# A change to a kernel

A Trainium2 kernel in raw Bass. Each change is traced through the code before it is run; then its result is given, and at the end why.

## The inputs

From the reference program:

~~~python
kernel_name = 'mk_flamingo_gated_d4_seqx_r8_41e615'
~~~

The reference program's inputs, by name, type and shape:

~~~text
x: float32 [4, 256, 256]
ctx_1024: float32 [4, 256, 128]
fside_BxSx2_0: float32 [4, 256, 2]
fside_BxS2xS2_0: float32 [4, 256, 256]
g_xattn: float32 [4]
g_ffn: float32 [4]
L0_xattn_in_proj_w: float32 [256, 128]
L0_xattn_conv_w: float32 [256, 4]
L0_xattn_conv_b: float32 [256]
L0_xattn_x_proj_w: float32 [40, 256]
L0_xattn_dt_proj_w: float32 [256, 8]
L0_xattn_dt_proj_b: float32 [256]
L0_xattn_A_log: float32 [256, 16]
L0_xattn_D: float32 [256]
L0_ffn_A: float32 [8, 64, 256]
L0_ffn_B: float32 [8, 256, 64]
L0_ffn_Wr: float32 [8, 256]
L0_ffn_br: float32 [8]
L1_xattn_Wq: float32 [256, 2048]
L1_xattn_Wk: float32 [128, 2048]
L1_xattn_Wv: float32 [128, 2048]
L1_xattn_Wo: float32 [2048, 256]
L1_xattn_gq: float32 [128]
L1_xattn_gk: float32 [128]
L1_ffn_w_gate: float32 [1024, 256]
L1_ffn_w_up: float32 [1024, 256]
L1_ffn_w_down: float32 [256, 1024]
L2_xattn_Wq: float32 [256, 256]
L2_xattn_Wkv: float32 [128, 512]
L2_xattn_Wout: float32 [256, 256]
L2_xattn_bout: float32 [256]
L2_ffn_gate_w: float32 [8, 256]
L2_ffn_w_up: float32 [8, 1024, 256]
L2_ffn_w_down: float32 [8, 256, 512]
L3_ffn_gate_w: float32 [256, 768]
L3_ffn_up_w: float32 [256, 768]
L3_ffn_down_w: float32 [768, 256]
L3_ffn_gate_scale: float32 [768]
L3_ffn_up_scale: float32 [768]
L3_ffn_down_scale: float32 [256]
~~~

## The kernel

This version passes the check below. Parts that the changes do not touch are left out, as marked.

~~~python
from contextlib import ExitStack
import numpy as np
import concourse.bass as bass
from concourse import mybir
ALU = mybir.AluOpType
ACT = mybir.ActivationFunctionType
AX = mybir.AxisListType
F32 = mybir.dt.float32
BF16 = mybir.dt.bfloat16
F16 = mybir.dt.float16
P = 128
NB, SEQ, DM = 4, 256, 256
NT = NB * SEQ // P
# ... lines 14 to 25 left out
def await_count(engine, semaphore, value):
    if isinstance(value, int) and value <= 0:
        return
    engine.wait_ge(semaphore, value)
# ... lines 30 to 33 left out
        self.X = sb("X", [P, NT, DM])
# ... lines 35 to 44 left out
        self.bank = ctx.enter_context(nc.psum_tensor("bank", [P, 8, HALF], F32))
# ... lines 46 to 79 left out
class Stage:
    def __init__(self, core, name):
        self.core, self.nc, self.name = core, core.nc, name
# ... lines 83 to 97 left out
    def sem(self, name):
        self.core.semaphores.append(self.nc.alloc_semaphore(name=f"{self.name}_{name}"))
        return self.core.semaphores[-1]
# ... lines 101 to 135 left out
    def norm_bring(self, act):
        c = self.core
        for h in range(2):
            act.wait_ge(self.turned, 4 * (h + 1))
            for k in range(DC):
                act.copy(c.xnT[:, k, h * HALF:(h + 1) * HALF], c.bank[:, 2 * k + h, :]).then_inc(self.xnT_ready, 1)
# ... lines 142 to 153 left out
def stage_ssm(core):
# ... lines 155 to 161 left out
    with core.stage("ssm") as s:
# ... lines 163 to 192 left out
        S = {n: s.sem(n) for n in names}
        b_in = [s.sem(f"b_in{r}") for r in range(NROW)]
        bank = core.bank
# ... lines 196 to 199 left out
        with nc.Block() as block:
# ... lines 201 to 304 left out
            def _(act):
# ... lines 306 to 317 left out
                act.copy(w_xT[:, :], bank[0:DR, 4, 0:CC * P]).then_inc(S["w_xT_ready"], 1)
                act.wait_ge(S["chained"], 1)
                act.copy(w_c[:, :, :], bank[:, 5, :].rearrange("p (k n) -> p k n", k=CC)).then_inc(S["w_c_ready"], 1)
                input_of(0)
                act.wait_ge(S["s_s"], 16)
                act.copy(select[:, :], select_in[:, :]).then_inc(S["select_ready"], 1)
# ... lines 324 to 345 left out
                act.copy(two(x_rows[:, :]), bank[0:2 * NS, 4:6, :]).then_inc(S["rows_ready"], 1)
# ... lines 347 to 495 left out
def stage_lora_moe(core):
# ... lines 497 to 500 left out
    with core.stage("lora") as s:
# ... lines 502 to 518 left out
        core.vo_in = s.sem("vo_in")
# ... lines 520 to 522 left out
        h_done, masked, h_turned, hT_ready, out_done, added = (s.sem(n) for n in (
            "h_done", "masked", "h_turned", "hT_ready", "out_done", "added"))
        bank = core.bank
        lgp = bank[:, 4, 0:2 * P].rearrange("p (h j r) -> p j h r", h=2, j=4)[:, :, :, 0:NE]
        gate = core.gates[:, 4:5]
        with nc.Block() as block:
# ... lines 529 to 548 left out
            def _(pe):
# ... lines 550 to 572 left out
                def out(t):
                    pe.wait_ge(hT_ready, t + 1)
                    if t >= 2:
                        pe.wait_ge(added, t - 1)
# ... lines 577 to 579 left out
                    last.then_inc(out_done, 1)
# ... lines 581 to 599 left out
            def _(act):
# ... lines 601 to 613 left out
                act.copy(l_rows[:, :], bank[:, 7, 0:SEQ]).then_inc(l_brought, 1)
                act.wait_ge(shifted, 1)
                act.activation(e8[:, :, :], lg[:, :, :], ACT.Exp).then_inc(exps, 1)
                for t in range(NT):
                    act.wait_ge(h_turned, t + 1)
                    if t >= 2:
                        act.wait_ge(out_done, t - 1)
                    act.copy(hmT[:, t % 2, :, :], bank[:, 2 + t % 2, :]).then_inc(hT_ready, 1)
# ... lines 622 to 649 left out
            def _(dve):
# ... lines 651 to 671 left out
                def add(t):
                    dve.wait_ge(out_done, t + 1)
                    dve.scalar_tensor_tensor(core.X[:, t, :], bank[:, 5 + t % 2, 0:DM], gate, core.X[:, t, :],
                                             ALU.mult, ALU.add).then_inc(added, 1)
# ... lines 676 to 720 left out
def stage_attention_16(core):
    nc, d = core.nc, core.dram
    NH, HD = 16, 128
# ... lines 724 to 727 left out
    with core.stage("a16") as s:
# ... lines 729 to 752 left out
        names = ("backs", "wq_hi", "wq_split", "xn_hi", "xn_split", "c_hi", "c_split", "wk_split", "vo_topped", "vo_sum", "vo_step", "vo_scaled", "vo_hi_ready", "vo_split",
                 "gain_done", "k_done", "k_squared", "k_brought", "k_sums", "k_logs", "k_rows", "k_spread", "key_ready", "vo_done", "vo_ready",
                 "added", "q_done", "q_squared", "q_ready", "q_sums", "q_logs", "q_rows", "q_turned", "q_factors", "s_done", "top", "bias_ready",
                 "exp_done", "inv_ready", "p_ready", "p_turned", "hi_ready", "pT_ready", "mix_done", "mix_hi_ready", "mix_ready", "out_done", "rounded", "tern_done")
        S = {n: s.sem(n) for n in names}
        bank = core.bank
# ... lines 759 to 770 left out
        with nc.Block() as block:
# ... lines 772 to 785 left out
            def _(pe):
# ... lines 787 to 910 left out
                def out(n, m, j):
# ... lines 912 to 915 left out
                    if first and n == NH:
                        pe.wait_ge(S["added"], j + 1)
# ... lines 918 to 923 left out
                    last.then_inc(S["out_done"], 1)
# ... lines 925 to 978 left out
            def _(act):
                def bring_vo(g):
                    act.wait_ge(S["vo_done"], g + 1)
                    act.copy(wvo[:, 2 * g:2 * g + 2, :], bank[:, VO_BANK[g % 4], :].rearrange("p (k n) -> p k n", k=2)
# ... lines 983 to 1061 left out
                def mix_high(n, j):
                    i = 2 * n + j
                    act.wait_ge(S["mix_done"], i + 1)
                    await_count(act, S["out_done"], 2 * n + (j - 1))
# ... lines 1066 to 1148 left out
            def _(dve):
# ... lines 1150 to 1256 left out
                def mix_low(n, j):
                    i = 2 * n + j
                    dve.wait_ge(S["mix_hi_ready"], i + 1)
                    await_count(dve, S["out_done"], 2 * n + (j - 1))
                    dve.scalar_tensor_tensor(mix_half[:, 1, j, :], bank[:, 5, 0:SEQ], 1.0 / P_SCALE, mix_half[:, 0, j, :],
                                             ALU.mult, ALU.subtract).then_inc(S["mix_ready"], 1)
                def add(m, j):
                    dve.wait_ge(S["vo_step"], 9)
                    dve.wait_ge(S["out_done"], 2 * NH * (m + 1) - 1 + j)
                    for q in range(2):
                        t = 4 * m + 2 * j + q
                        last = dve.scalar_tensor_tensor(core.X[:, t, :], bank[:, j, q * DM:(q + 1) * DM], out_back[:, 0:1],
                                                        core.X[:, t, :], ALU.mult, ALU.add)
                    last.then_inc(S["added"], 1)
                def first_unit():
                    top(0, 0)
                    factor(0, 0)
                    scale_top(0, 0, 0)
                    top(0, 1)
                    scale_top(0, 0, 1)
                    scale_keys(PAIRS - 1, 0)
                    invert(0, 0)
                    scale_keys(PAIRS - 1, 1)
                    vo_low(2)
                    invert(0, 1)
                    for j in range(2, 4):
                        scale_keys(PAIRS - 1, j)
                    bring(0, 0)
                    query_low(2, 0)
                def unit(n, p, later=True):
                    top(n, 0)
                    factor(n, p)
                    scale_top(n, p, 0)
                    mix_low(n - 1, 0)
                    bring(n - 1, 1)
                    if isinstance(n, int) and n == NH + 1:
                        add(0, 1)
                    invert(n, 0)
                    top(n, 1)
                    scale_top(n, p, 1)
                    mix_low(n - 1, 1)
                    if isinstance(n, int) and n == 1:
                        vo_low(3)
                    invert(n, 1)
                    bring(n, 0)
                    if later:
                        query_low(n + 2, p)
                first_unit()
                unit(1, 1)
                with dve.Fori(1, NH // 2) as i:
                    for p in range(2):
                        unit(2 * i + p, p)
                unit(NH, 0)
                add(0, 0)
                unit(NH + 1, 1)
                with dve.Fori(NH // 2 + 1, NH - 1) as i:
                    for p in range(2):
                        unit(2 * i + p, p)
                unit(2 * NH - 2, 0, later=False)
                unit(2 * NH - 1, 1, later=False)
                mix_low(2 * NH - 1, 0)
                bring(2 * NH - 1, 1)
                mix_low(2 * NH - 1, 1)
                for j in range(2):
                    add(1, j)
def stage_bitnet(core):
    nc, d = core.nc, core.dram
    FF = 1024
    FC = FF // P
    QMAX = 128.0
    EPS = 1e-5
    NW = DC * FF
    with core.stage("bit") as s:
        tern, wback = core.tern, core.wback
        w_gate, w_up = (tern[i][:, :].rearrange("p (c f) -> p c f", c=DC) for i in range(2))
        w_down = tern[2][:, :].rearrange("p (c f) -> p c f", c=FC)
        hadamard = s.sb("hadamard", [P, 3, P])
        amax, qscale, back, gback, uback = (s.sb(n, [P, NT]) for n in ("amax", "qscale", "back", "gback", "uback"))
        shifted = s.sb("shifted", [P, 2, DM])
        xq = s.sb("xq", [P, NT, DM], BF16)
        xqT = s.sb("xqT", [P, DC, NTOK], BF16)
        silu, up = s.sb("silu", [P, 2, HALF]), s.sb("up", [P, 2, HALF])
        inter = s.sb("inter", [P, 2, HALF])
        interT = s.sb("interT", [P, 2, HALF])
        fly = s.sb("fly", [P, 2, FF])
        fly2 = s.sb("fly2", [P, HALF])
        amax2, qscale2, back2 = (s.sb(n, [P, NT]) for n in ("amax2", "qscale2", "back2"))
        out_scale = s.sb("out_scale", [P, 1])
        fq = s.sb("fq", [P, 2, FF], BF16)
        fqT = s.sb("fqT", [P, 2, FC, P], BF16)
        consts, step = s.sem("consts"), s.sem("step")
        xq_scaled, xq_shifted = s.sem("xq_scaled"), s.sem("xq_shifted")
        xq_ready, xq_turned, xqT_ready = (s.sem(n) for n in ("xq_ready", "xq_turned", "xqT_ready"))
        gate_up, silu_done, inter_ready, inter_turned, interT_ready = (s.sem(n) for n in (
            "gate_up", "silu_done", "inter_ready", "inter_turned", "interT_ready"))
        negated = s.sem("negated")
# ... lines 1353 to 1358 stand in the diff
        XQ_BANK = (5, 7)
        with nc.Block() as block:
            @block.sync
            def _(sp):
                for k in range(2):
                    sp.dma_start(hadamard[:, k, :], d["hadamard"]).then_inc(consts, 16)
            @block.tensor
            def _(pe):
                def turn_xq(t):
                    pe.wait_ge(xq_ready, t + 1)
                    await_count(pe, xqT_ready, t - 1)
                    for c in range(DC):
                        last = pe.transpose(half_bf(XQ_BANK[t % 2])[:, c * P:(c + 1) * P], xq[:, t, c * P:(c + 1) * P],
                                            core.identh[:, :])
                    last.then_inc(xq_turned, 1)
                def gate_and_up(n):
                    t, h = n // 2, n % 2
                    pe.wait_ge(xqT_ready, t + 1)
                    await_count(pe, silu_done, n)
                    await_count(pe, up_done, n)
                    for k, w in enumerate((w_gate, w_up)):
                        for c in range(DC):
                            last = pe.matmul(bank[:, k, :], xqT[:, c, t * P:(t + 1) * P],
                                             w[:, c, h * HALF:(h + 1) * HALF], start=c == 0, stop=c == DC - 1)
                    last.then_inc(gate_up, 1)
                def turn(n):
                    pe.wait_ge(inter_ready, n + 1)
                    if n >= 1:
                        pe.wait_ge(interT_ready, n)
                    for j in range(4):
                        last = pe.transpose(bank[:, 2, j * P:(j + 1) * P], inter[:, n % 2, j * P:(j + 1) * P],
                                            core.ident[:, :])
                    last.then_inc(inter_turned, 1)
                def transform(n):
                    t, h = n // 2, n % 2
                    pe.wait_ge(interT_ready, n + 1)
                    await_count(pe, h_read if h else h_copied, t)
                    for j in range(4):
                        last = pe.matmul(bank[:, 3 + h, j // 2 * 2 * P:(j // 2 + 1) * 2 * P],
                                         interT[:, n % 2, j * P:(j + 1) * P],
                                         hadamard[:, j % 2:j % 2 + 2, :].rearrange("p k n -> p (k n)"),
                                         start=j % 2 == 0, stop=j % 2 == 1)
                    last.then_inc(h_done, 1)
                def turn_fq(t):
                    pe.wait_ge(fq_ready, t + 1)
                    if t >= 1:
                        pe.wait_ge(fqT_ready, t)
                    for j in range(FC):
                        last = pe.transpose(half_bf(5)[:, j * P:(j + 1) * P], fq[:, t % 2, j * P:(j + 1) * P],
                                            core.identh[:, :])
# ... lines 1409 to 1417 stand in the diff
                turn_xq(1)
                gate_and_up(0)
                turn_xq(2)
                turn_xq(3)
                gate_and_up(1)
                pe.wait_ge(negated, 1)
                for n in range(2 * NT):
                    turn(n)
                    if n + 2 < 2 * NT:
                        gate_and_up(n + 2)
                    if n % 2 == 0 and n >= 6:
                        down(n // 2 - 3)
                    transform(n)
                    if n in (2, 3):
                        turn_xq(2 * n)
                        turn_xq(2 * n + 1)
                    if n % 2 == 1 and n >= 5:
                        turn_fq(n // 2 - 2)
                down(NT - 3)
                for t in (NT - 2, NT - 1):
                    turn_fq(t)
                    down(t)
            @block.scalar
            def _(act):
                s.norm_root(act)
                act.preload_act_table_set("silu_and_others")
                def bring_xq(t):
                    act.wait_ge(xq_turned, t + 1)
                    act.copy(xqT[:, :, t * P:(t + 1) * P], half_bf(XQ_BANK[t % 2])[:, 0:DC * P].rearrange("p (c n) -> p c n", c=DC)
                             ).then_inc(xqT_ready, 1)
                def silu_of(n):
                    act.wait_ge(gate_up, n + 1)
                    if n >= 2:
                        act.wait_ge(inter_ready, n - 1)
                    act.activation(silu[:, n % 2, :], bank[:, 0, :], ACT.Silu, scale=gback[:, n // 2:n // 2 + 1]
                                   ).then_inc(silu_done, 1)
                    act.activation(up[:, n % 2, :], bank[:, 1, :], ACT.Copy, scale=uback[:, n // 2:n // 2 + 1]
                                   ).then_inc(up_done, 1)
                def bring_half(t):
                    act.wait_ge(h_done, 2 * t + 1)
                    await_count(act, h_read, t)
                    act.copy(fly2[:, :], bank[:, 3, :]).then_inc(h_copied, 1)
                def bring(n):
                    act.wait_ge(inter_turned, n + 1)
                    if n >= 2:
                        act.wait_ge(h_done, n - 1)
                    act.copy(interT[:, n % 2, :], bank[:, 2, :]).then_inc(interT_ready, 1)
                def bring_fq(t):
                    act.wait_ge(fq_turned, t + 1)
                    if t >= 2:
                        act.wait_ge(out_done, t - 1)
                    act.copy(fqT[:, t % 2, :, :], half_bf(5)).then_inc(fqT_ready, 1)
                for t in range(2):
                    bring_xq(t)
                act.wait_ge(xq_scaled, 1)
                silu_of(0)
                for t in range(2, 4):
                    bring_xq(t)
                silu_of(1)
                act.wait_ge(xq_scaled, 2)
                for n in range(2 * NT):
                    if n % 2 == 1:
                        bring_half(n // 2)
                    bring(n)
                    if n + 2 < 2 * NT:
                        silu_of(n + 2)
                    if n in (2, 3):
                        bring_xq(2 * n)
                        bring_xq(2 * n + 1)
# ... lines 1487 to 1493 stand in the diff
                pool.tensor_scalar(hadamard[:, 2, :], hadamard[:, 1, :], -1.0, None, ALU.mult).then_inc(negated, 1)
                def inter_of(n):
                    pool.wait_ge(silu_done, n + 1)
                    pool.wait_ge(up_done, n + 1)
                    await_count(pool, inter_turned, n - 1)
                    pool.tensor_tensor(inter[:, n % 2, :], up[:, n % 2, :], silu[:, n % 2, :], ALU.mult).then_inc(inter_ready, 1)
                for n in range(2 * NT):
                    inter_of(n)
            @block.vector
            def _(dve):
                steps = [0]
                def chain(ins):
                    steps[0] += 1
                    ins.then_inc(step, 1)
                    dve.wait_ge(step, steps[0])
                halves = [range(h * NT // 2, (h + 1) * NT // 2) for h in range(2)]
                for tiles in halves:
                    for t in tiles:
                        dve.bn_stats(core.stats[:, t, :], core.X[:, t, :]).then_inc(s.stats_done, 1)
                    for t in tiles:
                        dve.wait_ge(s.stats_done, t + 1)
                        dve.bn_aggr(core.meanvar[:, t, :], core.stats[:, t, :]).then_inc(s.aggr_done, 1)
                def quantize(h, tiles):
                    cols = slice(tiles[0], tiles[-1] + 1)
                    dve.wait_ge(s.root_done, h + 1)
                    dve.reciprocal(core.rstd[:, cols], core.rstd[:, cols]).then_inc(s.rstd_done, 1)
                    dve.wait_ge(s.rstd_done, h + 1)
                    for t in tiles:
                        dve.tensor_scalar(core.xn[:, t, :], core.X[:, t, :], core.meanvar[:, t, 0:1], core.rstd[:, t:t + 1],
                                          ALU.subtract, ALU.mult).then_inc(s.xn_ready, 1)
                    dve.wait_ge(s.xn_ready, tiles[-1] + 1)
                    chain(dve.tensor_reduce(amax[:, cols], core.xn[:, cols, :], AX.X, ALU.max, apply_absolute_value=True))
                    chain(dve.tensor_scalar(amax[:, cols], amax[:, cols], EPS, None, ALU.max))
                    chain(dve.reciprocal(qscale[:, cols], amax[:, cols]))
                    chain(dve.tensor_scalar(qscale[:, cols], qscale[:, cols], QMAX, None, ALU.mult))
                    for t in tiles[0::2]:
                        for u in (t, t + 1):
                            dve.tensor_scalar(shifted[:, u % 2, :], core.xn[:, u, :], qscale[:, u:u + 1], ROUND,
                                              ALU.mult, ALU.add).then_inc(xq_shifted, 1)
                        if t == tiles[0]:
                            chain(dve.reciprocal(back[:, cols], qscale[:, cols]))
                        for u in (t, t + 1):
                            dve.wait_ge(xq_shifted, u + 1)
                            dve.tensor_scalar(xq[:, u, :], shifted[:, u % 2, :], ROUND, QMAX - 1, ALU.subtract, ALU.min
                                              ).then_inc(xq_ready, 1)
                        if t == tiles[0]:
                            chain(dve.tensor_scalar(gback[:, cols], back[:, cols], wback[:, 0:1], None, ALU.mult))
                            dve.tensor_scalar(uback[:, cols], back[:, cols], wback[:, 1:2], None, ALU.mult).then_inc(xq_scaled, 1)
                for h, tiles in enumerate(halves):
                    quantize(h, tiles)
                dve.wait_ge(xq_scaled, 2)
                chain(dve.tensor_scalar(out_scale[:, :], wback[:, 2:3], gate, 1.0 / 32, ALU.mult, ALU.mult))
                def butterflies(t):
                    dve.wait_ge(h_done, 2 * t + 2)
                    f0, f1 = fly[:, 0, :], fly[:, 1, :]
                    pair = lambda a, m: a.rearrange("p (a two b) -> p a two b", two=2, b=m * P)
                    dve.wait_ge(h_copied, t + 1)
                    chain(dve.tensor_tensor(fly[:, 0, 0:HALF], fly2[:, :], bank[:, 4, :], ALU.add))
                    dve.tensor_tensor(fly[:, 0, HALF:FF], fly2[:, :], bank[:, 4, :], ALU.subtract).then_inc(h_read, 1)
                    dve.wait_ge(h_read, t + 1)
                    pa, pb = pair(f0, 2), pair(f1, 2)
                    dve.tensor_tensor(pb[:, :, 0, :], pa[:, :, 0, :], pa[:, :, 1, :], ALU.add)
                    chain(dve.tensor_tensor(pb[:, :, 1, :], pa[:, :, 0, :], pa[:, :, 1, :], ALU.subtract))
                    col = slice(t, t + 1)
                    chain(dve.tensor_reduce(amax2[:, col], f1, AX.X, ALU.max, apply_absolute_value=True))
                    chain(dve.tensor_scalar(amax2[:, col], amax2[:, col], 1.0 / 128, EPS / 4, ALU.mult, ALU.max))
                    chain(dve.reciprocal(qscale2[:, col], amax2[:, col]))
                    chain(dve.tensor_scalar(f0, f1, qscale2[:, col], ROUND, ALU.mult, ALU.add))
                    if t >= 2:
                        dve.wait_ge(fq_turned, t - 1)
                    dve.tensor_scalar(fq[:, t % 2, :], f0, ROUND, QMAX - 1, ALU.subtract, ALU.min).then_inc(fq_ready, 1)
# ... lines 1565 to 1579 stand in the diff
    SCALE = float(HD) ** -0.5
    FREQS = (1.0, 0.01)
    PI = 3.1415925
    TURN_HI, TURN_LO = 6.28125, 2 * float(np.pi) - 6.28125
    EXPONENT = 0x7F800000
    TINY = 1e-30
    TOP = 2.0 ** 11
    XN_TOP = float(DM) ** 0.5
    SHIFT = 24
    SHIFT_ONE = 2.0 ** 13
    VW = HD + 1
    QUAD = 4
    ROWS = P // QUAD
    NQ = NH // QUAD
    NSTEP = NB * NQ
    AHEAD = 4
    NBLOCK = NSTEP // 2
    NSH = 4
    with core.stage("a32") as s:
        wq, wkv, wout = s.sb("wq", [P, DC, DM]), s.sb("wkv", [P, 2 * DM]), s.sb("wout", [P, DC, DM])
        later = core.wup[:, EARLY:, :].rearrange("p e n -> p (e n)")
        prob = later[:, 0:6 * 4 * SEQ].rearrange("p (f k n) -> p f k n", f=6, k=4)
        k_stack = later[:, 6 * 4 * SEQ:].bitcast(F16).rearrange("p (u n) -> p u n", u=NQ)
        later = core.wdn[:, EARLY:, :].rearrange("p e n -> p (e n)")
        q_stack = later[:, 0:NQ * NTOK // 2].bitcast(F16).rearrange("p (u n) -> p u n", u=NQ)
        ctxT = later[:, NQ * NTOK // 2:]
        bout = s.sb("bout", [P, DM])
        ident16 = s.sb("ident16", [P, P], F16)
        tall = s.sb("tall", [P, 4])
        bound, power, w_scale, exp_scale = s.sb("bound", [P, 2]), s.sb("power", [P, 2]), s.sb("w_scale", [P, 2]), s.sb("exp_scale", [P, 1])
        pos = s.sb("pos", [P, NT, 2])
        angle, turns, trig = (s.sb(n, [P, NT, 2, 4]) for n in ("angle", "turns", "trig"))
        cos8, sin8 = s.sb("cos8", [P, NT, 2, HD]), s.sb("sin8", [P, NT, 2, HD])
        straight, crossed = s.sb("straight", [P, 2, 2 * DM]), s.sb("crossed", [P, 2, 2 * DM])
        roped = s.sb("roped", [P, 2, 2 * DM])
        slots = s.sb("slots", [P, 2, 2, NH, ROWS], F16)
        values = s.sb("values", [P, NT, NH, VW])
        tops, shift = s.sb("tops", [P, 3, 2, 2 * QUAD]), s.sb("shift", [2 * QUAD, NSH, SEQ], F16)
        outT = s.sb("outT", [P, 2, SEQ])
        inverse, attn = s.sb("inverse", [P, 2, 2, QUAD]), s.sb("attn", [P, NT, DM])
        attnT = s.sb("attnT", [P, 2, DC, P])
        names = ("w_in", "pos_in", "step", "angles_ready", "trig_done", "tall_ready", "bounded", "ident16_ready",
                 "slots_clear", "values_one", "banks_clear", "qk_done", "values_done", "crossed_r", "roped_ready",
                 "hi_ready", "lo_ready", "v_ready", "turned32", "q_stacked", "k_stacked", "found", "top_done", "experts_in",
                 "top_turned", "shift_ready", "st_done", "exp_done", "av_done", "outT_ready", "quad_turned",
                 "inv_done", "attn_ready", "attn_turned", "attnT_ready", "out_done", "bias_added", "added")
        S = {n: s.sem(n) for n in names}
        placed = [s.sem(f"placed{k}") for k in range(NSH)]
        bank = core.bank
        half = lambda j: bank[:, j, :].bitcast(F16)
        gate = core.gates[:, 2:3]
        def turned_bank(n):
            return 6 if n == 0 else 7
        def find_banks(f, p):
            return 2 * ((2 * f + p + 1) % 3 if f < AHEAD else (4 * (f - AHEAD) + 2 * p + 1) % 3)
        def score_banks(f, p):
            return 2 * ((4 * f + 2 * p) % 3)
        with nc.Block() as block:
            @block.sync
            def _(sp):
                sp.dma_start(wkv[:, :], d["l2x_kv"]).then_inc(S["w_in"], 16)
                sp.dma_start(ctxT[:, :], d["ctxT"]).then_inc(S["w_in"], 16)
                sp.dma_start(pos[:, :, :], d["pos"].rearrange("(t p) k -> p t k", p=P)).then_inc(S["pos_in"], 16)
                for dst, n in ((wq, "l2x_q"), (wout, "l2x_out")):
                    sp.dma_start(dst[:, :, :], d[n].rearrange("(c p) n -> p c n", p=P)).then_inc(S["w_in"], 16)
                sp.dma_start(bout[:, :], d["l2x_bout"].partition_broadcast(P)).then_inc(S["w_in"], 16)
                for n in range(NBLOCK):
                    b, u = n // (NQ // 2), 2 * (n % (NQ // 2))
                    sp.wait_ge(S["shift_ready"], n + 1)
                    for k in range(2):
                        sp.dma_start(q_stack[SHIFT:P:ROWS, u + k, b * SEQ:(b + 1) * SEQ],
                                     shift[QUAD * k:QUAD * (k + 1), n % NSH, :]).then_inc(placed[n % NSH], 16)
                    if 2 <= n < 2 + EARLY:
                        load_expert(sp, core, n - 2).then_inc(S["experts_in"], 16)
                    elif 2 + EARLY <= n < 2 + 2 * EARLY:
                        load_expert_back(sp, core, n - 2 - EARLY).then_inc(S["experts_in"], 16)
                sp.wait_ge(S["experts_in"], 2 * EARLY * 16)
            @block.tensor
            def _(pe):
                s.norm_tensor(pe)
# ... lines 1660 to 1815 left out
                for t in range(NT):
# ... lines 1817 to 1819 left out
                    if t >= 2:
                        pe.wait_ge(S["added"], t - 1)
                    for c in range(DC):
                        last = pe.matmul(bank[:, 2 + t % 2, 0:DM], attnT[:, t % 2, c, :], wout[:, c, :], start=c == 0, stop=c == DC - 1)
                    last.then_inc(S["out_done"], 1)
            @block.scalar
            def _(act):
                s.norm_scalar(act)
                act.copy(ident16[:, :], core.ident[:, :]).then_inc(S["ident16_ready"], 1)
# ... lines 1829 to 1833 left out
                def bring_values(t):
                    act.wait_ge(S["values_done"], t + 1)
                    act.copy(values[:, t, :, 0:HD], bank[:, 3, 0:DM].rearrange("p (h d) -> p h d", d=HD)
                             ).then_inc(S["v_ready"], 1)
                def high(t):
# ... lines 1839 to 1841 left out
                    for k in range(2):
# ... lines 1843 to 1845 left out
                        last = act.copy(dst, src.unsqueeze(2).to_broadcast([P, NH, 2, HD]))
                    last.then_inc(S["hi_ready"], 1)
                def bring_q(t):
                    act.wait_ge(S["turned32"], t + 1)
                    act.copy(q_stack[:, :, t * P:(t + 1) * P], half(4 + 2 * (t % 2)).rearrange("p (u n) -> p u n", u=NQ)
# ... lines 1851 to 1867 left out
                def exps(f, p):
# ... lines 1869 to 1871 left out
                    at = score_banks(f, p)
                    act.activation(prob[:, 2 * (f % 3) + p, :, :], bank[:, at:at + 2, :].rearrange(
                        "p j (t n) -> p (j t) n", t=2), ACT.Exp, scale=exp_scale[:, 0:1]).then_inc(S["exp_done"], 1)
                def bring_quad(f):
# ... lines 1876 to 1878 left out
                    act.copy(outT[:, f % 2, :], bank[:, 6 + f % 2, 0:SEQ]).then_inc(S["outT_ready"], 1)
# ... lines 1880 to 1891 left out
                for t in range(NT):
                    act.wait_ge(S["attn_turned"], t + 1)
                    if t >= 2:
                        act.wait_ge(S["out_done"], t - 1)
                    act.copy(attnT[:, t % 2, :, :], bank[:, t % 2, 0:DM].rearrange("p (c n) -> p c n", c=DC)
                             ).then_inc(S["attnT_ready"], 1)
            @block.gpsimd
            def _(pool):
# ... lines 1900 to 1904 left out
                def low(t):
                    pool.wait_ge(S["hi_ready"], t + 1)
                    for k in range(2):
                        src = roped[:, t % 2, k * DM:(k + 1) * DM].rearrange("p (h d) -> p h d", d=HD)
                        at = 2 if k else 1
                        last = pool.tensor_tensor(slots[:, t % 2, k, :, at * HD:(at + 1) * HD], src, slots[:, t % 2, k, :, 0:HD],
# ... lines 1911 to 1929 left out
            def _(dve):
# ... lines 1931 to 1976 left out
                at = lambda a, e: a.rearrange("p (k h n two) -> p k h n two", k=2, two=2, n=HD // 2)[:, :, :, :, e]
                def rotate(t):
# ... lines 1979 to 1982 left out
                    for e in range(2):
                        last = dve.tensor_tensor(at(crossed[:, t % 2, :], e), at(bank[:, t % 3, :], 1 - e),
# ... lines 1985 to 1996 left out
                def top_pair(f, p):
# ... lines 1998 to 2001 left out
                    first, at = QUAD * (f % 2) + 2 * p, find_banks(f, p)
                    dve.tensor_reduce(tops[:, f // 2 % 3, :, first:first + 2].rearrange("p q h -> p h q"),
                                      bank[:, at:at + 2, :].rearrange("p h (q n) -> p h q n", q=2),
# ... lines 2005 to 2030 left out
                for t in range(NT):
                    dve.wait_ge(S["out_done"], t + 1)
                    dve.scalar_tensor_tensor(core.X[:, t, :], bank[:, 2 + t % 2, 0:DM], gate, core.X[:, t, :],
                                             ALU.mult, ALU.add).then_inc(S["added"], 1)
# ... lines 2035 to 2040 left out
def stage_moe(core):
    nc, d = core.nc, core.dram
    NE, FF = 8, 512
# ... lines 2044 to 2050 left out
    with core.stage("moe") as s:
# ... lines 2052 to 2058 left out
        before, ones_h = s.sb("before", [P, P], BF16), s.sb("ones_h", [P, P], BF16)
# ... lines 2060 to 2093 left out
        core.x_back = [s.sem(f"x_back{h}") for h in range(2)]
# ... lines 2095 to 2097 left out
        bank = core.bank
# ... lines 2099 to 2107 left out
        with nc.Block() as block:
# ... lines 2109 to 2230 left out
            def _(act):
# ... lines 2232 to 2237 left out
                act.copy(l_rows[:, :], bank[:, 7, 0:SEQ]).then_inc(l_brought, 1)
                act.wait_ge(shifted, 1)
                act.activation(e8[:, :, :], lg[:, :, :], ACT.Exp).then_inc(exps, 1)
                def bring_x(i):
# ... lines 2242 to 2244 left out
                    act.copy(xT[:, i % 2, :, :], bank[:, 5, 0:DM].rearrange("p (c n) -> p c n", c=DC)
# ... lines 2246 to 2251 left out
                def bring_a(i):
# ... lines 2253 to 2255 left out
                    act.copy(aT[:, i % 2, :, :], bank[:, 4, :].rearrange("p (c n) -> p c n", c=JC)).then_inc(aT_ready, 1)
# ... lines 2257 to 2441 left out
def stage_smooth_quant(core):
# ... lines 2443 to 2445 left out
    with core.stage("sq") as s:
# ... lines 2447 to 2469 left out
        both = lambda n: [s.sem(f"{n}{r}") for r in range(2)]
# ... lines 2471 to 2477 left out
        bank = core.bank
# ... lines 2479 to 2484 left out
        half_bf = lambda b: bank[:, b, :].bitcast(BF16)
        XB, WB = ((4, 5), (6,)), ((6, 7), (7,))
        with nc.Block() as block:
# ... lines 2488 to 2493 left out
            def _(pe):
# ... lines 2495 to 2500 left out
                def turn_ints(r, ints, dst, banks, h):
                    pe.wait_ge(ints[r], h + 1)
                    for c in range(CHUNKS[r]):
                        for t in range(NT // 2 * h, NT // 2 * (h + 1)):
                            last = pe.transpose(half_bf(banks[r][c])[:, t * P:(t + 1) * P],
# ... lines 2506 to 2518 left out
                def quantised(r):
                    C = CHUNKS[r]
# ... lines 2521 to 2544 left out
            def _(act):
# ... lines 2546 to 2555 left out
                def quantised(r):
# ... lines 2557 to 2563 left out
                    act.copy(xqT[r][:, :, :], half_bf_banks(XB[r])).then_inc(x_back[r], 1)
                    scale_row(r, 0)
                    act.wait_ge(w_turned[r], 1)
                    act.copy(wqT[r][:, 0, :], half_bf(WB[r][0])).then_inc(w_back[r], 1)
# ... lines 2568 to 2584 left out
            def _(dve):
# ... lines 2586 to 2603 left out
                def quantised(r):
                    C = CHUNKS[r]
# ... lines 2606 to 2610 left out
                    at = lambda k: slice((k % C) * NB + k // C, (k % C) * NB + k // C + 1)
                    for dst, values in ((diag_inv, inverse[r]), (diag, smooth[r])):
                        for h in range(C):
                            diagonals(dst, range(4 * h, 4 * h + 4), lambda k: values[:, at(k)]).then_inc(diag_s[r], 1)
# ... lines 2615 to 2627 left out
                    if C == 2:
                        dve.wait_ge(w_turned[r], 1)
                        dve.tensor_copy(wqT[r][:, 1, :], half_bf(WB[r][1])).then_inc(w_back[r], 1)
# ... lines 2631 to 2659 left out
def stage_fp8_ffn(core):
    nc, d = core.nc, core.dram
    FF = 768
    JC = FF // P
    with core.stage("fp8") as s:
# ... lines 2665 to 2672 left out
        gate_up, silu_done, fused, out_done, times, added = (s.sem(n) for n in (
            "gate_up", "silu_done", "fused", "out_done", "times", "added"))
        bank = core.bank
# ... lines 2676 to 2680 left out
        with nc.Block() as block:
            @block.tensor
            def _(pe):
# ... lines 2684 to 2697 left out
                for t in range(NT):
# ... lines 2699 to 2704 left out
                    if t % 2 == 1:
                        last.then_inc(out_done, 1)
            @block.scalar
            def _(act):
# ... lines 2709 to 2720 left out
                def high_part(n):
                    act.wait_ge(fused, n + 1)
                    act.copy(part_of(0, n), fuse[:, n % 2, :]).then_inc(f_hi, 1)
                silu_of(0)
                for n in range(2 * JC):
# ... lines 2726 to 2728 left out
                    if n >= 1:
                        act.wait_ge(f_rested, n)
                        act.copy(part_of(1, n - 1), f_rest[:, (n - 1) % 2, :]).then_inc(f_mid, 1)
                act.wait_ge(f_rested, 2 * JC)
                act.copy(part_of(1, 2 * JC - 1), f_rest[:, 1, :]).then_inc(f_mid, 1)
# ... lines 2734 to 2742 left out
            def _(dve):
# ... lines 2744 to 2764 left out
                for t in range(NT):
                    dve.wait_ge(out_done, t // 2 + 1)
                    if t >= 2:
                        dve.wait_ge(added, t - 1)
# ... lines 2769 to 2771 left out
                    dve.scalar_tensor_tensor(core.X[:, t, :], scaled[:, t % 2, :], gate, core.X[:, t, :],
                                             ALU.mult, ALU.add).then_inc(added, 1)
def build(nc, dram):
    with ExitStack() as ctx:
        core = Core(nc, ctx, dram)
# ... lines 2777 to 2839 left out
def _constants(np):
# ... lines 2841 to 2848 left out
    return {"row_of_ones": np.ones(32 * SEQ, bf16), "row_of_zeros": np.zeros(32 * SEQ, bf16),
            "ident": eye, "identh": eye.astype(bf16), "hadamard": h,
            "rank8": np.broadcast_to(np.arange(8, 0, -1, dtype=np.float32), (P, 8)).copy(),
# ... lines 2852 to 2868 left out
~~~

## The check

Each version is built for the chip and then run in the instruction-level simulator with its race detector on. The run must end, and the outputs must be finite and agree with the reference within bounds. A version can fail by a data race, a semaphore race, a deadlock, NaN or inf, wrong values, a read of memory that it has not written, or a refusal by the build. The simulator fills memory that was never written with NaN and refuses most reads of bytes that still belong to an earlier tile.

## Change 1, to the kernel above

~~~diff
--- before.py
+++ after.py
@@ -1353,6 +1353,7 @@
         up_done, h_copied = s.sem("up_done"), s.sem("h_copied")
         h_done, h_read, fq_ready, fq_turned, fqT_ready, out_done, added = (s.sem(n) for n in (
             "h_done", "h_read", "fq_ready", "fq_turned", "fqT_ready", "out_done", "added"))
+        last_half = s.sem("last_half")
         bank = core.bank
         gate = core.gates[:, 5:6]
         half_bf = lambda b: bank[:, b, :].bitcast(BF16)
@@ -1409,9 +1410,13 @@
                     last.then_inc(fq_turned, 1)
                 def down(t):
                     pe.wait_ge(fqT_ready, t + 1)
-                    await_count(pe, added, t)
+                    await_count(pe, added, t - 1)
+                    if t == 1:
+                        pe.wait_ge(xqT_ready, NT)
+                    if t == NT - 1:
+                        pe.wait_ge(last_half, 1)
                     for j in range(FC):
-                        last = pe.matmul(bank[:, 6, 0:DM], fqT[:, t % 2, j, :], w_down[:, j, :],
+                        last = pe.matmul(bank[:, 6 + t % 2, 0:DM], fqT[:, t % 2, j, :], w_down[:, j, :],
                                          start=j == 0, stop=j == FC - 1)
                     last.then_inc(out_done, 1)
                 turn_xq(0)
@@ -1487,7 +1492,9 @@
                     if n % 2 == 1 and n >= 5:
                         bring_fq(n // 2 - 2)
                 bring_fq(NT - 2)
-                bring_fq(NT - 1)
+                act.wait_ge(fq_turned, NT)
+                act.wait_ge(out_done, NT - 2)
+                act.copy(fqT[:, 1, 0:FC // 2, :], half_bf(5)[:, 0:FC // 2 * P]).then_inc(fqT_ready, 1)
             @block.gpsimd
             def _(pool):
                 pool.wait_ge(consts, 2 * 16)
@@ -1565,15 +1572,18 @@
                     chain(dve.tensor_tensor(back2[:, col], amax2[:, col], out_scale[:, :], ALU.mult))
                 def add(t):
                     dve.wait_ge(out_done, t + 1)
-                    dve.scalar_tensor_tensor(core.X[:, t, :], bank[:, 6, 0:DM], back2[:, t:t + 1], core.X[:, t, :],
+                    dve.scalar_tensor_tensor(core.X[:, t, :], bank[:, 6 + t % 2, 0:DM], back2[:, t:t + 1], core.X[:, t, :],
                                              ALU.mult, ALU.add).then_inc(added, 1)
                 for t in range(NT):
                     if t >= 3:
                         add(t - 3)
                     await_count(dve, fq_ready, t)
                     butterflies(t)
-                for t in range(NT - 3, NT):
-                    add(t)
+                add(NT - 3)
+                add(NT - 2)
+                dve.wait_ge(fq_turned, NT)
+                dve.tensor_copy(fqT[:, 1, FC // 2:FC, :], half_bf(5)[:, FC // 2 * P:FC * P]).then_inc(last_half, 1)
+                add(NT - 1)
 def stage_attention_32(core):
     nc, d = core.nc, core.dram
     NH, HD = 32, 8
~~~

### Trace

1. The diff, hunk by hunk.
 - A new semaphore `last_half` is made in stage "bit".
 - `down(t)`: the wait on `added` drops from t to t-1. A wait on `xqT_ready` >= NT is added at t=1, and one on `last_half` >= 1 at t=NT-1. The output bank changes from 6 to 6 + t % 2.
 - ScalarE tail: `bring_fq(NT - 1)` becomes waits on `fq_turned` NT and `out_done` NT-2, then a copy of the first four chunks of bank 5 into `fqT[:, 1, 0:4, :]`.
 - VectorE `add(t)` reads bank 6 + t % 2.
 - VectorE tail: add(5), add(6), a wait on `fq_turned` NT, a `tensor_copy` of the other four chunks of bank 5 with an increment of `last_half`, then add(7).

2. Constants: NT = 4*256/128 = 8, FC = 1024/128 = 8, and 2*NT = 16. `half_bf(5)` is one 2 KiB bank seen as 1024 bf16. The halves are therefore columns 0:512 and 512:1024, and each destination is [P, 4, 128], also 512 elements per partition.

3. Is the output bank free when `down(t)` starts? `down(2)` writes bank 6, last read by add(0), and waits `added` >= 1. `down(5)` writes bank 7, last read by add(3), and waits 4. `down(7)` writes bank 7, last read by add(5), and waits 6. `added` is incremented only by the adds, in order on VectorE, so t-1 means add(t-2) is complete. Two-bank rotation is covered.

4. Bank 7 is also `XQ_BANK[1]`. The transposes turn_xq(5) and turn_xq(7) are issued at n=3 of the PE loop. `down(1)` comes at n=8. ScalarE reads bank 7 for the last time in bring_xq(7), which brings `xqT_ready` to 8. `down(1)` waits for 8. `down(0)` uses bank 6, which no xq transpose touches. The new wait closes this place.

5. Accumulation state: `start=j == 0` is the first matmul of each group, and each group has its own bank. A group runs eight matmuls consecutively on PE. Alternating banks leaves no second group open in one bank.

6. Can the adds now deadlock? VectorE runs add(t-3) before butterflies(t). At t=3 it needs `out_done` 1, from `down(0)` at n=6, which needs fqT of tile 0 and nothing later. Middle trip t=5: add(2) needs `down(2)` at n=10, which waits `added` >= 1, already given by add(0). Last loop trip t=7: add(4) needs `down(4)` at n=14, which waits `added` 3. Each is satisfied by earlier work.

7. The tail on PE: turn_fq(5) at n=15, then down(5), turn_fq(6), down(6), turn_fq(7), down(7). VectorE: add(5) after `out_done` 6, add(6) after `out_done` 7, then `fq_turned` 8. turn_fq(7) waits `fq_ready` 8, given in butterflies(7), and `fqT_ready` 7, given by bring_fq(6). Neither needs the VectorE copy. `down(7)` needs `fqT_ready` 8 and `last_half` 1, and add(7) stands after the copy. There is no cycle.

8. Does anything overwrite `fqT[:, 1]` while down(5) reads it? ScalarE waits `out_done` >= 6, which is down(5). VectorE has passed add(6), which waited 7. Both writers are behind down(5), and they write disjoint chunks. `down(7)` waits for both signals, so it reads all eight chunks complete.

9. Does the VectorE read of bank 5 follow its writes? `fq_turned` reaches 8 only with the last transpose of turn_fq(7), so the data exist. No later transpose overwrites bank 5 in the stage. Values are right if the accesses are undisturbed.

10. Operands: VectorE may read bf16 in PSUM at an element-aligned address, and its output is in SBUF. The source is 2-D and the destination 3-D. On ScalarE the same pairing was already used by `bring_fq`. On VectorE the printed `tensor_copy` into `wqT` drops its middle index, so it does not settle that form; element counts agree, and no printed line shows a refusal.

11. Two engines now touch bank 5. ScalarE's copy is released by `fq_turned` >= 8 (its `out_done` >= 6 is met earlier, since down(5) precedes turn_fq(7) on PE). VectorE's copy is released by the same `fq_turned` >= 8 once add(6) is through. Does any line order the two? ScalarE increments `fqT_ready`, for which VectorE does not wait. VectorE increments `last_half`, which only PE awaits. Nothing orders them.

12. Do they overlap in time? add(6) is released when down(6) ends, while PE performs eight transposes of turn_fq(7). It reads 256 columns, comparable to that span. Both copies then start close to `fq_turned` = 8, and each handles 512 elements per partition. Overlap is the likely schedule, on all 128 partitions.

13. Does disjointness of columns save this? The Trainium skill's PSUM page says that two different engines in the same bank and quadrant at once raise `PSUM_COLLISION`, reads against reads and disjoint columns included, and that colliding readers mostly get wrong data. Splitting bank 5 by columns gives no separation. Before the change, only ScalarE read bank 5 after a turn.

14. The remaining pairs: ScalarE on banks 0 to 3 against VectorE on bank 4 are unchanged. PE writing bank 6 or 7 against VectorE's add uses opposite parity or an ordered `out_done`/`added` pair. `last_half` has a single increment and a single wait, so it is clean.

15. Weighing: slot reuse, bank rotation, the bank 7 handover and progress all close. The one fault is the unordered read of bank 5 by ScalarE and VectorE after `fq_turned` 8. It would be met as a PSUM bank conflict; the remaining doubt is whether the detector counts two reads.

Verdict before the run: it fails with a data race (chance of passing: 36 in 100).

### Result

The version failed with a data race.

~~~text
PsumBankConflict: PSUM bank conflict (core 0): Activation READ(bank) and the earlier DVE READ(bank) both use PSUM bank 5, partitions 0-31, and nothing orders them: the earlier instruction is DVE instruction #841 and engine Activation is only synchronized with DVE instructions through #837.
Prior Instruction I-4954 : DVE TensorCopy wait:S[bit_fq_turned]>=8 out=[dt.bfloat16@bit_fqT_set+1536:[[2048, 128], [1, 512]]] in=[dt.bfloat16@bank_set+5632:[[8192, 128], [1, 512]]]  update:S[bit_last_half]++1
Current Instruction I-4604 : ACT TensorCopy wait:S[bit_out_done]>=6 out=[dt.bfloat16@bit_fqT_set+1024:[[2048, 128], [1, 512]]] in=[dt.bfloat16@bank_set+5120:[[8192, 128], [1, 512]]]  update:S[bit_fqT_ready]++1
~~~

## Trying a fix

Steps 11 to 13 found it: DVE instruction #841 and Activation's I-4604 both read bank 5, at +5632 and +5120, while Activation is synchronized only through #837. The halves need separate banks; sending the last four chunks to spent bank 1 keeps the copies parallel.

~~~diff
--- before.py
+++ after.py
@@ -1406,5 +1406,6 @@
                         pe.wait_ge(fqT_ready, t)
                     for j in range(FC):
-                        last = pe.transpose(half_bf(5)[:, j * P:(j + 1) * P], fq[:, t % 2, j * P:(j + 1) * P],
+                        turn_bank = 1 if t == NT - 1 and j >= FC // 2 else 5
+                        last = pe.transpose(half_bf(turn_bank)[:, j * P:(j + 1) * P], fq[:, t % 2, j * P:(j + 1) * P],
                                             core.identh[:, :])
                     last.then_inc(fq_turned, 1)
@@ -1583,5 +1584,5 @@
                 add(NT - 2)
                 dve.wait_ge(fq_turned, NT)
-                dve.tensor_copy(fqT[:, 1, FC // 2:FC, :], half_bf(5)[:, FC // 2 * P:FC * P]).then_inc(last_half, 1)
+                dve.tensor_copy(fqT[:, 1, FC // 2:FC, :], half_bf(1)[:, FC // 2 * P:FC * P]).then_inc(last_half, 1)
                 add(NT - 1)
 def stage_attention_32(core):
~~~

VectorE now reads bank 1 and ScalarE bank 5. Bank 1 was last read for `up_done` 16; `inter_of(15)` waits for it, and PE's `turn(15)` waits for `inter_ready` 16, so the transposes of `turn_fq(7)` come later. `fq_turned` 8 carries that order to VectorE and covers both halves. No semaphore or memory is added. The remaining risk is an ordering fault elsewhere that the conflict hid, which looks small. Chance of passing: 90 in 100.

The patched version passed the check.

The patched version passed, so splitting the turned tile over banks 5 and 1 satisfies the check; it was not run on a chip. It cures the fault: the two copies remain unordered, but use different banks, and no wait is added. The change keeps its bank rotation and its split copy, giving up only a spare bank 1 at the tail. Both edits were tested together. The try's "The halves need separate banks" is too strict: they need them only while the copies stay unordered, and a wait that orders one copy after the other would also remove the conflict in bank 5.

## Why change 1 failed

The deciding rule is on the Trainium skill's PSUM page: two engines may not access one bank and quadrant at once, two reads and disjoint columns included. Before the change, `bring_xq` and `bring_fq` made ScalarE the one reader of every tile turned into bank 5 in this stage, so no second engine's read could meet its reads there. If the reads overlap on a chip, the page measured `PSUM_COLLISION` and mostly wrong data (not run).

The trace in hindsight. The forecast was right, and steps 11 to 13 decided it. Step 4 is false in "turn_xq(5) and turn_xq(7) are issued at n=3": `if n in (2, 3)` with `turn_xq(2 * n + 1)` puts turn_xq(5) at n=2 and turn_xq(7) at n=3. Its conclusion stands, since `down(1)` waits for `xqT_ready` 8.

Step 12 estimated the timing; the message shows only the missing order, not an overlap on a chip. The result settles step 15's doubt, since READ against READ is reported. It also settles step 10's: the VectorE copy was built, with input and output both as [1, 512] runs. As far as the check reaches, the pass of the patched version shows that no second fault stood behind the conflict.

To carry over. When a PSUM evacuation is split between ScalarE and VectorE, check the bank and quadrant of each half, because disjoint columns of one bank and quadrant still need an order between the two reads. A shared wait on the producer orders neither reader after the other.
